# Cosine self-attention block, then windowed-attention layers with gated feed-forward

A Trainium2 kernel in raw Bass, and a series of changes to it. Each change is traced through the code, then its result is given.

The kernel treats NB sequences of 512 tokens: a first loop over NB normalizes them and runs full attention per head, and a loop over L layers then runs windowed attention on 128-token blocks and a gated feed-forward on whole sequences. TensorE writes eight PSUM banks, ScalarE and VectorE read them, GpSimd runs Newton steps and products in SBUF, and the sync queue loads weights. Most buffers, such as `st`, `fin`, `fT`, `fd` and `fh`, exist once and are refilled in each pass, so semaphores order readers before the next writer. A semaphore may start with a credit that the sync queue adds through `sp.sem_inc(s, credit)`, and `at(name, n)` adds that credit to the count that a wait asks for. The Trainium skill's page "PSUM — Partial Sum Buffer" states that VectorE and ScalarE queues are strict FIFO and that matmuls complete in program order, so one increment on the last instruction of a group covers the group.

## The inputs

The reference program's inputs, by name, type and shape:

~~~text
L0_attn_x: float32 [8, 512, 128]
L0_attn_w_qkv: float32 [128, 3072]
L0_attn_w_out: float32 [1024, 128]
L0_attn_b_out: float32 [128]
L0_attn_logit_scale: float32 [16, 1, 1]
L0_ffn_Wqkv: float32 [6, 128, 3072]
L0_ffn_q_scale: float32 [6, 64]
L0_ffn_k_scale: float32 [6, 64]
L0_ffn_Wo: float32 [6, 1024, 128]
L0_ffn_ln_g: float32 [6, 128]
L0_ffn_ln_b: float32 [6, 128]
L0_ffn_W1: float32 [6, 128, 682]
L0_ffn_b1: float32 [6, 682]
L0_ffn_W2: float32 [6, 341, 128]
L0_ffn_b2: float32 [6, 128]
~~~

## The kernel

This version passes the check below. Parts that the changes do not touch are left out, as marked.

~~~python
from contextlib import ExitStack
import numpy as np
import concourse.bass as bass
from concourse import mybir
P = 128
ALU = mybir.AluOpType
ACT = mybir.ActivationFunctionType
F32 = mybir.dt.float32
I32 = mybir.dt.int32
BF16 = mybir.dt.bfloat16
X = mybir.AxisListType.X
DIM = 128
H, DH = 16, 64
PAIRS = H // 2
INNER = H * DH
WIN = 32
KEYS = 2 * WIN
SEQ = 512
NU = SEQ // P
NW = P // WIN
QK_SCALE = 8.0
MAX_LOG_SCALE = float(np.log(1.0 / 0.01))
NORM_FLOOR = 1e-24
EPS = 1e-5
FH = int(DIM * 4 * 2 / 3)
CH = [P, P, FH - 2 * P]
NC = len(CH)
ONES_ROW = 96
NEG = -1e30
RS = 11
RS_POOL = 12
TILES = H * NU
def build(nc, x_in, consts, a_logit, a_bout, a_wqk, a_wv, a_wo, l_wqk, l_wv, l_wo, l_scale, l_w1, l_w2, l_small, out):
    NB = x_in.shape[0]
    L = l_w1.shape[0]
    NBLK = NB * NU
    x_dram = x_in.rearrange("b (k p) d -> p (b k) d", p=P)
    out_dram = out.rearrange("b (k p) d -> b p k d", p=P)
    with ExitStack() as ctx:
        def sb(name, shape, dt=F32):
            return ctx.enter_context(nc.sbuf_tensor(name, shape, dt))
        credits = {}
        def sem(name, credit=0):
            s = ctx.enter_context(nc.semaphore(name))
            credits[name] = (s, credit)
            return s
        def at(name, n):
            return n + credits[name][1]
        x = sb("x", [P, NBLK * DIM])
        acc = sb("acc", [P, NBLK * DIM])
        xin = sb("xin", [P, 2, DIM])
        xsT = sb("xsT", [P, WIN + SEQ + 1])
        xdup = sb("xdup", [P, NW, 2, KEYS])
        xw = sb("xw", [P, NU, NW, DIM])
        qk = sb("qk", [P, 2 * INNER])
        sq = sb("sq", [P, 2 * INNER])
        t12 = sb("t12", [P, 4 * INNER])
        qn = sb("qn", [P, 2 * INNER])
        qT = sb("qT", [P, PAIRS, P])
        kpad = sb("kpad", [P, H, WIN + SEQ])
        es = sb("es", [P, INNER])
        pn = sb("pn", [P, INNER])
        pT = sb("pT", [P, PAIRS, P])
        y = sb("y", [P, H, P])
        wqk = sb("wqk", [P, 2 * INNER])
        wv = sb("wv", [P, PAIRS, DIM])
        wo = sb("wo", [P, PAIRS, DIM])
        mh = sb("mh", [P, H, DIM])
        cst = sb("cst", [P, P + 2 * KEYS])
        tab = sb("tab", [P, 2, NU, 2, DH])
        tabl = sb("tabl", [P, 2, NU, 2, DH])
        qks = sb("qks", [P, 2, DH])
        mask = sb("mask", [P, 2, H // 2, KEYS], BF16)
        identb = sb("identb", [P, P], BF16)
        onesd = sb("onesd", [P, P])
        ss = sb("ss", [P, 2 * H])
        c15 = sb("c15", [P, 2 * H])
        rn = sb("rn", [P, 2 * H])
        rt = sb("rt", [P, 2 * H])
        mx = sb("mx", [P, H])
        den = sb("den", [P, H])
        rden = sb("rden", [P, H])
        sc = sb("sc", [P, H])
        boutb = sb("boutb", [P, DIM])
        st = sb("st", [P, NU, 6])
        agg = sb("agg", [P, NU, 2])
        mv = sb("mv", [P, NBLK, 2])
        av = sb("av", [P, NBLK])
        rstd = sb("rstd", [P, NBLK])
        artmp = sb("artmp", [P, NBLK])
        ass = sb("ass", [P, 2, 2 * H])
        arn = sb("arn", [P, 2, 2 * H])
        art = sb("art", [P, 2, 2 * H])
        amx = sb("amx", [P, 4])
        anm = sb("anm", [P, 4])
        aden = sb("aden", [P, 4])
        ardn = sb("ardn", [P, 4])
        w1 = sb("w1", [P, 2 * FH])
        w1s = sb("w1s", [P, 2 * FH])
        w2 = sb("w2", [P, NC, DIM])
        sm = sb("sm", [P, 2 + 2 * NC])
        b1s = sb("b1s", [P, 2 * NC])
        fh = sb("fh", [P, NC, SEQ])
        ident = cst[:, 0:P]
        t1 = t12[:, 0:2 * INNER]
        t2 = t12[:, 2 * INNER:4 * INNER]
        kflat = kpad[:].rearrange("p h c -> p (h c)")
        qTA = kflat[:, 0:PAIRS * SEQ].rearrange("p (h c) -> p h c", h=PAIRS)
        kTA = kflat[:, PAIRS * SEQ:2 * PAIRS * SEQ].rearrange("p (h c) -> p h c", h=PAIRS)
        pTA = t12[:].rearrange("p (s k q) -> p s k q", s=2, k=NU)
        eA = es[:].rearrange("p (s k) -> p s k", s=2)
        yA = y[:].rearrange("p h c -> p (h c)")
        xnb = pn[:, 0:SEQ]
        qkA, sqA = (qk[:], t1), (sq[:], t2)
        qnA = (qn[:], xw[:].rearrange("p u w d -> p (u w d)"))
        xnT = xsT[:, WIN:WIN + SEQ]
        fin = qk[:, 0:SEQ]
        fT = qk[:, SEQ:2 * SEQ]
        fdg = qk[:, 2 * SEQ:3 * SEQ]
        fd = sq[:, 0:SEQ]
        fsq = sq[:, SEQ:2 * SEQ]
        fxn = sq[:, 2 * SEQ:3 * SEQ]
        fg = t12[:, 0:2 * SEQ].rearrange("p (s c) -> p s c", s=2)
        ps = ctx.enter_context(nc.psum_tensor("ps", [P, 8 * 512], F32))
        def bank(n, w=1):
            return ps[:, 512 * n:512 * (n + w)]
        pool0, pool1, pool2, pool3 = bank(0, 2), bank(2, 2), bank(4, 2), bank(6, 2)
        ps_out, ps_x = bank(6), bank(7)
        sbank = (0, 1, 7)
        s_ld = sem("s_ld")
# ... lines 131 to 134 left out
        s_mask = sem("s_mask")
        s_row = sem("s_row")
        s_zero = sem("s_zero")
        s_sc = sem("s_sc")
        s_m = sem("s_m")
        s_msb = sem("s_msb")
        s_tab = sem("s_tab")
        s_rs = sem("s_rs")
        l_fl = sem("l_fl")
        l_gs = sem("l_gs")
        l_rs = sem("l_rs")
        a_st = sem("a_st")
        a_mv = sem("a_mv")
        a_mvc = sem("a_mvc", 1)
        a_xn = sem("a_xn")
        a_xcp = sem("a_xcp", 1)
        a_xt = sem("a_xt")
        a_xtsb = sem("a_xtsb")
        a_pj = sem("a_pj")
        a_qk = sem("a_qk", 1)
        a_sq = sem("a_sq")
        a_ss = sem("a_ss")
        a_fl = sem("a_fl")
        a_gs = sem("a_gs")
        a_rs = sem("a_rs")
        a_dev = sem("a_dev")
# ... lines 161 to 215 left out
        f_xt = sem("f_xt", 1)
        f_T = sem("f_T")
        f_mu = sem("f_mu")
        f_d = sem("f_d")
        f_sq = sem("f_sq")
        f_var = sem("f_var")
        f_dg = sem("f_dg")
        f_bc = sem("f_bc")
        f_xn = sem("f_xn", 1)
        f_u = sem("f_u", 1)
        f_g = sem("f_g")
        f_h = sem("f_h", 2)
        f_o = sem("f_o", 1)
        f_x = sem("f_x", 1)
        s_fin = sem("s_fin")
        s_out = sem("s_out")
        def keys(odd, u):
            rows = slice(odd * DH, (odd + 1) * DH)
            return (kpad[rows].rearrange("p (a s) c -> p a s c", s=2)[:, :, odd, WIN + u * P:WIN + (u + 1) * P],
                    pool1[rows].rearrange("p (h c) -> p h c", h=PAIRS))
        def layer_blocks(eng, l, turn):
            g0 = l * NBLK
            for c in (-3, -2, -1):
                turn(g0, 0, c, False)
            if NB > 1:
                with eng.Fori(0, NB - 1) as b:
                    for c in range(NU):
                        turn(g0 + b * NU, b * NU, c, False)
            for c in range(NU):
                turn(g0 + (NB - 1) * NU, (NB - 1) * NU, c, True)
        def stages(c, last):
            return [c + k >= 0 and (not last or c + k < NU) for k in range(4)]
        def slot(h):
            return h % 2 * PAIRS + h // 2
        def heads(ap, n):
            return ap.rearrange("p (h d) -> p h d", h=n)
        def newton(pool, done, count, root, half, tmp):
            for step in range(RS_POOL):
                to, a, b, op = ((tmp, root, root, ALU.mult), (tmp, tmp, half, ALU.mult),
                                (tmp, c15[:], tmp, ALU.subtract), (root, root, tmp, ALU.mult))[step % 4]
                if step:
                    pool.wait_ge(done, count * RS_POOL + step)
                nc.gpsimd.tensor_tensor(to, a, b, op).then_inc(done, 1)
        def rsqrt(src, dst, tmp, calls, pre, const):
            steps = [0]
            def link(ins):
                steps[0] += 1
                ins.then_inc(s_rs, 1)
                if steps[0] < RS:
                    nc.vector.wait_ge(s_rs, calls * RS + steps[0])
            link(nc.vector.tensor_scalar(src[1], src[0], const, None, pre))
            v = src[1]
            link(nc.vector.tensor_scalar(dst.bitcast(I32), v.bitcast(I32), -0.5, float(0x5F3759DF), ALU.mult, ALU.add))
            for _ in range(3):
                link(nc.vector.scalar_tensor_tensor(out=tmp, in0=dst, scalar=-0.5, in1=dst, op0=ALU.mult, op1=ALU.mult))
                link(nc.vector.tensor_tensor(tmp, tmp, v, ALU.mult))
                link(nc.vector.scalar_tensor_tensor(out=dst, in0=tmp, scalar=1.5, in1=dst, op0=ALU.add, op1=ALU.mult))
        block = ctx.enter_context(nc.Block())
        @block.sync
        def _(sp):
            for s, credit in credits.values():
                if credit:
                    sp.sem_inc(s, credit)
            sp.dma_start(cst[:], consts[:, 0:P + 2 * KEYS]).then_inc(s_ld, 16)
            sp.dma_start(sc[:], a_logit.partition_broadcast(P)).then_inc(s_ld, 16)
            sp.dma_start(boutb[:], a_bout.partition_broadcast(P)).then_inc(s_ld, 16)
            sp.dma_start(tab[:].rearrange("p a b c d -> p (a b c d)"), consts[:, P + 2 * KEYS:]).then_inc(s_ld, 16)
            for b in range(NB):
                sp.dma_start(acc[:, b * SEQ:(b + 1) * SEQ].rearrange("p (k d) -> p k d", k=NU),
                             x_dram[:, b * NU:(b + 1) * NU, :]).then_inc(s_ld, 16)
            def attention_weights(wqk_dram, wv_dram, wo_dram):
                sp.dma_start(wqk[:], wqk_dram).then_inc(s_wa, 16)
                sp.dma_start(wv[:].rearrange("p h d -> p (h d)"), wv_dram).then_inc(s_wa, 16)
                sp.dma_start(wo[:].rearrange("p h d -> p (h d)"), wo_dram).then_inc(s_wa, 16)
            def layer_row(ap, l):
                return ap[bass.ds(l, 1)].rearrange("a p n -> (a p) n")
            def layer_attention_weights(l):
                attention_weights(layer_row(l_wqk, l), layer_row(l_wv, l), layer_row(l_wo, l))
            def ffn_weights(l):
                sp.dma_start(w1[:], layer_row(l_w1, l)).then_inc(s_wf, 16)
                sp.dma_start(w2[:].rearrange("p c d -> p (c d)"), layer_row(l_w2, l)).then_inc(s_wf, 16)
                sp.dma_start(sm[:], layer_row(l_small, l)).then_inc(s_wf, 16)
                sp.dma_start(qks[:].rearrange("p a d -> p (a d)"),
                             l_scale[bass.ds(l, 1)].rearrange("a n -> (a n)").partition_broadcast(P)).then_inc(s_wqs, 16)
            attention_weights(a_wqk, a_wv, a_wo)
            ffn_weights(0)
            sp.wait_ge(a_pj, 2 * NBLK)
            sp.wait_ge(s_m, 1)
            layer_attention_weights(0)
            if L > 1:
                with sp.Fori(1, L) as l:
                    sp.wait_ge(l_pk, l * NBLK)
                    layer_attention_weights(l)
                    sp.wait_ge(f_x, at("f_x", l * NB))
                    ffn_weights(l)
            with sp.Fori(0, NB) as b:
                sp.wait_ge(s_fin, b + 1)
                sp.dma_start(out_dram[bass.ds(b, 1)].rearrange("b p k d -> p (b k) d"),
                             x[:, bass.ds(b * SEQ, SEQ)].rearrange("p (k d) -> p k d", k=NU)).then_inc(s_out, 16)
            sp.wait_ge(s_out, 16 * NB)
        @block.gpsimd
        def _(pool):
            nc.gpsimd.memset(onesd[:], 1.0 / DIM).then_inc(s_avg, 1)
            nc.gpsimd.memset(c15[:], 1.5).then_inc(s_avg, 1)
            pool.wait_ge(s_avg, 2)
            with pool.Fori(0, NB) as b:
                pool.wait_ge(a_xn, b + 1)
                nc.gpsimd.tensor_copy(x[:, bass.ds(b * SEQ, SEQ)], xnb).then_inc(a_xcp, 1)
                for u in range(NU):
                    g = b * NU + u
                    pool.wait_ge(a_gs, g + 1)
                    newton(pool, a_rs, g, arn[:, u % 2], ass[:, u % 2], art[:, u % 2])
            pool.wait_ge(a_acc, at("a_acc", NB))
            nc.gpsimd.memset(xsT[:], 0.0).then_inc(s_zero, 1)
            nc.gpsimd.memset(kpad[:], 0.0).then_inc(s_zero, 1)
            def turn(g, lb, c, last):
                has = stages(c, last)
                if has[2]:
                    n = c + 2
                    for i in range(2):
                        half = slice(i * INNER, (i + 1) * INNER)
                        pool.wait_ge(l_rp, at("l_rp", (g + n) * 2 + (i + 1)))
                        rotated = nc.gpsimd.tensor_tensor(t1[:, half], t1[:, half], t2[:, half], ALU.add)
                    rotated.then_inc(l_rot, 1)
                    pool.wait_ge(l_rot, g + (n + 1))
                    pool.wait_ge(l_gs, g + (n + 1))
                    newton(pool, l_rs, g + n, rn[:], ss[:], rt[:])
                if has[1]:
                    n = c + 1
                    pool.wait_ge(l_rd, g + (n + 1))
                    pool.wait_ge(l_pt, at("l_pt", g + n))
                    nc.gpsimd.tensor_tensor(heads(pn[:], H), heads(es[:], H),
                                            rden[:].unsqueeze(2).to_broadcast([P, H, KEYS]), ALU.mult).then_inc(l_p, 1)
            with pool.Fori(0, L) as l:
                layer_blocks(pool, l, turn)
        @block.scalar
        def _(act):
# ... lines 353 to 360 left out
            with act.Fori(0, NB) as b:
# ... lines 362 to 379 left out
                for n in range(TILES + 2 * NU):
# ... lines 381 to 387 left out
                    if 1 <= n <= TILES:
# ... lines 389 to 393 left out
                        act.activation(pTA[:, h % 2, :, qb * P:(qb + 1) * P],
                                       bank(2 + m % 2).rearrange("p (k q) -> p k q", k=NU), ACT.Copy).then_inc(a_ptsb, 1)
                    if n >= 2 * NU and n % NU == 0:
                        h = n // NU - 2
                        act.wait_ge(a_y, b * H + (h + 1))
                        act.activation(yA[:, (h % 2) * SEQ:(h % 2 + 1) * SEQ], bank(4 + h % 2), ACT.Copy).then_inc(a_ysb, 1)
            def windows(u):
                a = xsT[:, u * P:u * P + KEYS]
                return bass.AP(a.tensor, a.offset, [list(a.ap[0]), [WIN, NW], [1, KEYS]])
            def copy_y(count, odd, done_y, copied, src):
                act.wait_ge(done_y, count)
                act.activation(y[:].rearrange("p (a s) (w q) -> p s w a q", s=2, w=NW)[:, odd],
                               src.rearrange("p (w a q) -> p w a q", w=NW, a=PAIRS), ACT.Copy).then_inc(copied, 1)
            def turn(g, lb, c, last):
                has = stages(c, last)
                if has[3]:
                    n = c + 3
                    act.wait_ge(l_xt, at("l_xt", g + (n - 1)))
                    act.activation(xin[:, n % 2], x[:, bass.ds((lb + n) * DIM, DIM)], ACT.Copy).then_inc(l_xin, 1)
                if has[2]:
                    n = c + 2
# ... lines 415 to 463 left out
                if has[1]:
                    n = c + 1
                    act.wait_ge(l_sub, at("l_sub", g + (n + 1)))
                    act.activation(es[:], es[:], ACT.Exp, scale=QK_SCALE).then_inc(l_e, 1)
            def ffn_in(n, b):
                act.wait_ge(f_xt, at("f_xt", n))
                act.activation(fin, x[:, bass.ds(b * SEQ, SEQ)], ACT.Copy).then_inc(f_in, 1)
            def ffn_copy(n):
                act.wait_ge(f_xt, at("f_xt", n + 1))
                act.activation(fT[0:DH, :], bank(0)[0:DH, :], ACT.Copy)
                act.activation(fT[DH:P, 1:SEQ], bank(0)[DH:P, 0:SEQ - 1], ACT.Copy).then_inc(f_T, 1)
            def ffn_square(n):
                act.wait_ge(f_d, n + 1)
                act.activation(fsq, fd, ACT.Square).then_inc(f_sq, 1)
            def ffn_gelu(n, c):
                act.wait_ge(f_u, at("f_u", n * NC + (c + 1)))
                act.wait_ge(f_h, at("f_h", n * NC + (c - 1)))
                act.activation(fg[0:CH[c], c % 2], bank((5, 7, 5)[c])[0:CH[c], :], ACT.Gelu,
                               bias=b1s[0:CH[c], NC + c:NC + c + 1]).then_inc(f_g, 1)
            act.wait_ge(s_zero, 2)
            act.wait_ge(a_xcp, at("a_xcp", NB))
            with act.Fori(0, L) as l:
                act.wait_ge(f_x, at("f_x", l * NB))
                layer_blocks(act, l, turn)
                act.wait_ge(l_x, at("l_x", (l + 1) * NBLK))
                ffn_in(l * NB, 0)
                act.wait_ge(f_xt, at("f_xt", l * NB + 1))
                act.activation(fT[DH:P, 0:1], xsT[DH:P, 0:1], ACT.Copy)
                ffn_copy(l * NB)
                ffn_in(l * NB + 1, 1)
                ffn_square(l * NB)
                ffn_copy(l * NB + 1)
                ffn_in(l * NB + 2, 2)
                act.wait_ge(f_bs, l + 1)
                def ffn_turn(n, b, ahead):
                    ffn_gelu(n, 0)
                    if ahead >= 1:
                        ffn_square(n + 1)
                    ffn_gelu(n, 1)
                    ffn_gelu(n, 2)
                    if ahead >= 2:
                        ffn_copy(n + 2)
                    if ahead >= 3:
                        ffn_in(n + 3, b + 3)
                with act.Fori(0, NB - 3) as b:
                    ffn_turn(l * NB + b, b, 3)
                for ahead in (2, 1, 0):
                    ffn_turn(l * NB + (NB - 1 - ahead), NB - 1 - ahead, ahead)
        @block.vector
        def _(dve):
            def fold(n):
                dve.wait_ge(s_m, n + 1)
                nc.vector.tensor_copy(mh[:].rearrange("p h d -> p (h d)"), bank(2, 4)).then_inc(s_msb, 1)
            dve.wait_ge(s_ld, 16 * (4 + NB))
            nc.vector.tensor_scalar(sc[:], sc[:], MAX_LOG_SCALE, None, ALU.min).then_inc(s_sc, 1)
            nc.vector.memset(fh[DH:P, NC - 1], 0.0).then_inc(s_row, 1)
            dve.wait_ge(s_row, 1)
            nc.vector.memset(fh[ONES_ROW:ONES_ROW + 1, NC - 1], 1.0).then_inc(s_row, 1)
            fold(0)
            dve.wait_ge(s_sc, 2)
            with dve.Fori(0, NB) as b:
                for u in range(NU):
                    if u == 0:
                        dve.wait_ge(a_mvc, at("a_mvc", b))
                    stat = nc.vector.bn_stats(st[:, u], acc[:, bass.ds(b * SEQ + u * P, P)])
                stat.then_inc(a_st, 1)
                dve.wait_ge(a_st, b + 1)
                nc.vector.memset(rt[:, 0:NU], 0.0)
                for u in range(NU):
                    stat = nc.vector.bn_aggr(agg[:, u], st[:, u])
                stat.then_inc(a_mv, 1)
                dve.wait_ge(a_mv, at("a_mv", b + 1))
                nc.vector.tensor_copy(mv[:, bass.ds(b * NU, NU)], agg[:]).then_inc(a_mvc, 1)
            dve.wait_ge(a_mvc, at("a_mvc", NB))
            rsqrt((mv[:, :, 1], av[:]), rstd[:], artmp[:], 0, ALU.add, EPS)
            dve.wait_ge(s_rs, RS)
            with dve.Fori(0, NB) as b:
                tokens = acc[:, bass.ds(b * SEQ, SEQ)]
                dve.wait_ge(a_xcp, at("a_xcp", b))
                nc.vector.tensor_tensor(heads(xnb, NU), heads(tokens, NU),
                                        mv[:, bass.ds(b * NU, NU), 0:1].to_broadcast([P, NU, DIM]), ALU.subtract).then_inc(a_dev, 1)
                dve.wait_ge(a_dev, b + 1)
                nc.vector.tensor_tensor(heads(xnb, NU), heads(xnb, NU),
                                        rstd[:, bass.ds(b * NU, NU)].unsqueeze(2).to_broadcast([P, NU, DIM]),
                                        ALU.mult).then_inc(a_xn, 1)
                def norms(u):
                    g = b * NU + u
                    half = ass[:, u % 2]
                    dve.wait_ge(a_sq, g + 1)
                    nc.vector.tensor_reduce(half, heads(sqA[u % 2], 2 * H), X, ALU.add).then_inc(a_ss, 1)
                    dve.wait_ge(a_ss, g + 1)
                    nc.vector.tensor_scalar(half, half, NORM_FLOOR, 0.5, ALU.max, ALU.mult).then_inc(a_fl, 1)
                    dve.wait_ge(a_fl, g + 1)
                    nc.vector.tensor_scalar(arn[:, u % 2].bitcast(I32), half.bitcast(I32), -0.5,
                                            float(0x5F3759DF - (1 << 22)), ALU.mult, ALU.add).then_inc(a_gs, 1)
                def normalize(u):
                    g, v = b * NU + u, u % 2
                    dve.wait_ge(a_rs, (g + 1) * RS_POOL)
                    dve.wait_ge(a_t, at("a_t", (g - 1) * 2))
                    nc.vector.tensor_tensor(heads(qnA[v], 2 * H), heads(qkA[v], 2 * H),
                                            arn[:, v].unsqueeze(2).to_broadcast([P, 2 * H, DH]), ALU.mult).then_inc(a_qn, 1)
                for u in range(0, NU, 2):
                    norms(u)
# ... lines 567 to 571 left out
                for n in range(TILES + 1):
                    if n < TILES:
                        h, i = n // NU, n % 4
                        dve.wait_ge(a_s, b * TILES + (n + 1))
                        nc.vector.tensor_reduce(amx[:, i:i + 1], bank(sbank[n % 3]), X, ALU.max).then_inc(a_mx, 1)
                        dve.wait_ge(a_mx, b * TILES + (n + 1))
                        nc.vector.tensor_scalar(anm[:, i:i + 1], amx[:, i:i + 1], sc[:, h:h + 1], -1.0,
# ... lines 579 to 591 left out
            FIRST = 1
            def scale_tables(l):
                dve.wait_ge(s_wqs, (l + 1) * 16)
                nc.vector.tensor_tensor(tabl[:, 0].rearrange("p b c d -> p b (c d)"), tab[:, 0].rearrange("p b c d -> p b (c d)"),
                                        qks[:].rearrange("p c d -> p (c d)").unsqueeze(1).to_broadcast([P, NU, 2 * DH]),
                                        ALU.mult)
                for lo, hi in ((0, DH // 2), (DH // 2, 0)):
                    t = nc.vector.tensor_tensor(tabl[:, 1, :, :, lo:lo + DH // 2], tab[:, 1, :, :, lo:lo + DH // 2],
                                                qks[:, :, hi:hi + DH // 2].unsqueeze(1).to_broadcast([P, NU, 2, DH // 2]),
                                                ALU.mult)
                t.then_inc(s_tab, 1)
                dve.wait_ge(s_tab, l + 1)
            def turn(g, lb, c, last):
                has = stages(c, last)
                def odd_keys(n):
                    dve.wait_ge(l_tk, at("l_tk", g + (n + 1)))
                    nc.vector.tensor_copy(*keys(1, n % NU)).then_inc(l_kT2, 1)
# ... lines 609 to 648 left out
                if has[0]:
                    n = c
                    dve.wait_ge(l_o, at("l_o", g + (n + 1)))
                    xb = x[:, bass.ds((lb + n) * DIM, DIM)]
                    nc.vector.tensor_tensor(xb, xb, ps_out[:, 0:DIM], ALU.add).then_inc(l_x, 1)
                if has[2]:
                    n = c + 2
                    dve.wait_ge(l_rs, (g + (n + 1)) * RS_POOL)
                    dve.wait_ge(l_tk, at("l_tk", g + n))
                    nc.vector.tensor_tensor(heads(qn[:], 2 * H), heads(t1, 2 * H),
                                            rn[:].unsqueeze(2).to_broadcast([P, 2 * H, DH]), ALU.mult).then_inc(l_qn, 1)
            def ffn_bias(l):
                dve.wait_ge(s_wf, (l + 1) * 48)
                nc.vector.tensor_scalar(w1s[:], w1[:], sm[:, 0:1], None, ALU.mult).then_inc(f_w, 1)
                dve.wait_ge(f_b, l + 1)
                for half in range(2):
                    c0 = half * NC
                    nc.vector.tensor_tensor(b1s[:, c0:c0 + NC - 1], sm[:, 2 + c0:1 + c0 + NC], bank(1)[:, c0:c0 + NC - 1], ALU.add)
                    last = nc.vector.tensor_tensor(b1s[0:CH[-1], c0 + NC - 1:c0 + NC], sm[0:CH[-1], 1 + c0 + NC:2 + c0 + NC],
                                                   bank(1)[0:CH[-1], c0 + NC - 1:c0 + NC], ALU.add)
                last.then_inc(f_bs, 1)
                dve.wait_ge(f_bs, l + 1)
            def ffn_deviation(n):
                dve.wait_ge(f_mu, n + 1)
                dve.wait_ge(f_xn, at("f_xn", n))
                nc.vector.tensor_tensor(fd, fT, bank(1), ALU.subtract).then_inc(f_d, 1)
            def ffn_rstd(n):
                dve.wait_ge(f_var, n + 1)
                rsqrt((bank(2)[:, 0:NU], ss[:, 0:NU]), rn[:, 0:NU], rt[:, 0:NU], n + FIRST, ALU.add, EPS)
                dve.wait_ge(s_rs, (n + (FIRST + 1)) * RS)
                for k in range(NU):
                    dg = nc.vector.tensor_scalar(fdg[:, k * P:(k + 1) * P], ident, rn[:, k:k + 1], float(DIM),
                                                 ALU.mult, ALU.mult)
                dg.then_inc(f_dg, 1)
            def ffn_norm(n):
                dve.wait_ge(f_bc, n + 1)
                dve.wait_ge(f_u, at("f_u", n * NC))
                nc.vector.tensor_tensor(fxn, fd, bank(3), ALU.mult).then_inc(f_xn, 1)
            def ffn_gate(n, c):
                dve.wait_ge(f_g, n * NC + (c + 1))
                if c == 0:
                    dve.wait_ge(f_o, at("f_o", n))
                nc.vector.scalar_tensor_tensor(out=fh[0:CH[c], c], in0=bank((4, 6, 4)[c])[0:CH[c], :],
                                               scalar=b1s[0:CH[c], c:c + 1], in1=fg[0:CH[c], c % 2],
                                               op0=ALU.add, op1=ALU.mult).then_inc(f_h, 1)
            def ffn_add(n, b):
                dve.wait_ge(f_o, at("f_o", n + 1))
                xb = x[:, bass.ds(b * SEQ, SEQ)]
                nc.vector.tensor_tensor(xb, xb, bank(6), ALU.add).then_inc(f_x, 1)
            with dve.Fori(0, L) as l:
                fold(l + 1)
                scale_tables(l)
                layer_blocks(dve, l, turn)
                n0 = l * NB
                ffn_bias(l)
                ffn_deviation(n0)
                ffn_rstd(n0)
                ffn_norm(n0)
                if NB > 1:
                    with dve.Fori(0, NB - 1) as b:
                        n = l * NB + b
                        ffn_deviation(n + 1)
                        ffn_gate(n, 0)
                        ffn_gate(n, 1)
                        ffn_rstd(n + 1)
                        ffn_gate(n, 2)
                        ffn_norm(n + 1)
                        ffn_add(n, b)
                for c in range(NC):
                    ffn_gate(l * NB + (NB - 1), c)
                ffn_add(l * NB + (NB - 1), NB - 1)
            dve.wait_ge(f_x, at("f_x", L * NB))
            with dve.Fori(0, NB) as b:
                xb = x[:, bass.ds(b * SEQ, SEQ)]
                nc.vector.tensor_tensor(xb, xb, acc[:, bass.ds(b * SEQ, SEQ)], ALU.add).then_inc(s_fin, 1)
        @block.tensor
        def _(pe):
            def fold(n):
                pe.wait_ge(s_wa, (n + 1) * 48)
                for h in range(H):
                    rows = slice(h % 2 * DH, (h % 2 + 1) * DH)
                    to = slot(h)
                    m = nc.tensor.matmul(bank(2 + to // 4)[:, to % 4 * DIM:(to % 4 + 1) * DIM], wv[rows, h // 2], wo[rows, h // 2],
                                         start=True, stop=True)
                m.then_inc(s_m, 1)
            def project(src, i, pool):
                for s in range(2):
                    m = nc.tensor.matmul(pool[:, s * 512:(s + 1) * 512], src,
                                         wqk[:, i * INNER + s * 512:i * INNER + (s + 1) * 512], start=True, stop=True)
                return m
            def transposes(i, pool, src):
                for a in range(PAIRS):
                    t = nc.tensor.transpose(pool[:, a * P:(a + 1) * P], src[:, i * INNER + a * P:i * INNER + (a + 1) * P], ident)
                return t
            pe.wait_ge(s_ld, 16 * (4 + NB))
            pe.wait_ge(s_avg, 1)
            pe.wait_ge(s_mask, 3)
            pe.wait_ge(s_row, 2)
            fold(0)
            pe.wait_ge(s_msb, 1)
            with pe.Fori(0, NB) as b:
                pe.wait_ge(a_xn, b + 1)
                for u in range(NU):
                    t = nc.tensor.transpose(ps_x[:, u * P:(u + 1) * P], xnb[:, u * P:(u + 1) * P], ident)
                t.then_inc(a_xt, 1)
                pe.wait_ge(a_xtsb, b + 1)
# ... lines 755 to 767 left out
                def scores(n):
                    h, qb = n // NU, n % NU
                    rows = slice(h % 2 * DH, (h % 2 + 1) * DH)
                    if n >= 3:
                        pe.wait_ge(a_e, b * TILES + (n - 2))
                    nc.tensor.matmul(bank(sbank[n % 3]), qTA[rows, h // 2, qb * P:(qb + 1) * P], kTA[rows, h // 2, :],
                                     start=True, stop=True).then_inc(a_s, 1)
                scores(0)
                scores(1)
                for n in range(TILES + 2 * NU + 1):
# ... lines 778 to 795 left out
                    if 0 <= h < H:
# ... lines 797 to 800 left out
                        if h == H - 1 and k == NU - 1:
                            m.then_inc(a_o, 1)
            def turn(g, lb, c, last):
                has = stages(c, last)
                if has[2]:
# ... lines 806 to 863 left out
                if has[3]:
                    n = c + 3
                    pe.wait_ge(l_xin, g + (n + 1))
                    pe.wait_ge(l_xwsb, at("l_xwsb", g + n))
                    nc.tensor.transpose(ps_x[:, 0:P], xin[:, n % 2], ident).then_inc(l_xt, 1)
                if has[0]:
                    n = c
# ... lines 871 to 876 left out
                if has[0]:
# ... lines 878 to 880 left out
                    for odd in range(2):
                        if odd:
                            pe.wait_ge(l_y1sb, at("l_y1sb", g + (n + 1)))
                        for h in range(odd, H, 2):
                            m = nc.tensor.matmul(ps_out[:, 0:DIM], y[:, h], mh[:, slot(h)], start=(h == 0), stop=(h == H - 1))
                    m.then_inc(l_o, 1)
            def windows_times(odd, n, pool):
                rows = slice(odd * KEYS, (odd + 1) * KEYS)
                for w in range(NW):
                    m = nc.tensor.matmul(pool[:, w * PAIRS * WIN:(w + 1) * PAIRS * WIN], xw[rows, n % NU, w],
                                         pT[rows, :, w * WIN:(w + 1) * WIN], start=True, stop=True)
                return m
            def ffn_transpose(n):
                pe.wait_ge(f_in, n + 1)
                for k in range(NU):
                    t = nc.tensor.transpose(bank(0)[:, k * P:(k + 1) * P], fin[:, k * P:(k + 1) * P], ident)
                t.then_inc(f_xt, 1)
            def ffn_mean(n):
                pe.wait_ge(f_T, n + 1)
                nc.tensor.matmul(bank(1), onesd[:], fT, start=True, stop=True).then_inc(f_mu, 1)
            def ffn_variance(n):
                pe.wait_ge(f_sq, n + 1)
                for k in range(NU):
                    m = nc.tensor.matmul(bank(2)[:, k:k + 1], fsq[:, k * P:(k + 1) * P], onesd[:, 0:1], start=True, stop=True)
                m.then_inc(f_var, 1)
            def ffn_spread(n):
                pe.wait_ge(f_dg, n + 1)
                nc.tensor.matmul(bank(3), onesd[:], fdg, start=True, stop=True).then_inc(f_bc, 1)
            def ffn_up(n, c):
                if c == 0:
                    pe.wait_ge(f_xn, at("f_xn", n + 1))
                elif c == 1:
                    pe.wait_ge(f_x, at("f_x", n))
                else:
                    pe.wait_ge(f_h, at("f_h", n * NC + 1))
                for half in range(2):
                    m = nc.tensor.matmul(bank((4, 6, 4)[c] + half)[0:CH[c], :],
                                         w1s[:, half * FH + c * P:half * FH + c * P + CH[c]], fxn, start=True, stop=True)
                m.then_inc(f_u, 1)
            def ffn_down(n):
                pe.wait_ge(f_h, at("f_h", n * NC + NC))
                for k in range(NU):
                    for c in range(NC):
                        rows = P if c < NC - 1 else ONES_ROW + 1
                        m = nc.tensor.matmul(bank(6)[:, k * DIM:(k + 1) * DIM], fh[0:rows, c, k * P:(k + 1) * P],
                                             w2[0:rows, c], start=(c == 0), stop=(c == NC - 1))
                m.then_inc(f_o, 1)
            with pe.Fori(0, L) as l:
                fold(l + 1)
                pe.wait_ge(s_msb, l + 2)
                layer_blocks(pe, l, turn)
                pe.wait_ge(l_x, at("l_x", (l + 1) * NBLK))
                pe.wait_ge(s_wf, (l + 1) * 48)
                pe.wait_ge(f_w, l + 1)
                for half in range(2):
                    for c in range(NC):
                        col = half * NC + c
                        m = nc.tensor.matmul(bank(1)[0:CH[c], col:col + 1],
                                             w1[:, half * FH + c * P:half * FH + c * P + CH[c]], sm[:, 1:2], start=True, stop=True)
                m.then_inc(f_b, 1)
                pe.wait_ge(f_bs, l + 1)
                ffn_transpose(l * NB)
                ffn_mean(l * NB)
                ffn_transpose(l * NB + 1)
                ffn_variance(l * NB)
                ffn_spread(l * NB)
                def ffn_turn(n, ahead):
                    ffn_up(n, 0)
                    if ahead >= 1:
                        ffn_mean(n + 1)
                    ffn_up(n, 1)
                    if ahead >= 1:
                        ffn_variance(n + 1)
                    ffn_up(n, 2)
                    if ahead >= 2:
                        ffn_transpose(n + 2)
                    if ahead >= 1:
                        ffn_spread(n + 1)
                    ffn_down(n)
                with pe.Fori(0, NB - 2) as b:
                    ffn_turn(l * NB + b, 2)
                for ahead in (1, 0):
                    ffn_turn(l * NB + (NB - 1 - ahead), ahead)
def constants():
    q = np.arange(P)[:, None]
    key = np.arange(KEYS)[None, :]
    inside = (q % WIN <= key) & (key <= q % WIN + WIN)
    first = inside & ((q >= WIN) | (key >= WIN))
    masks = [np.where(m, 0.0, NEG) for m in (first, inside)]
    half = np.arange(0, DH, 2, dtype=np.float32)
    inv_freq = (np.float32(1.0) / np.float32(10000.0) ** (half / np.float32(DH))).astype(np.float32)
    t = np.arange(SEQ, dtype=np.float32)
    freqs = t[:, None] * inv_freq[None, :]
    freqs = np.concatenate([freqs, freqs], -1)
    base = (half + np.float32(0.4 * DH)) / np.float32(1.4 * DH)
    scale = base[None, :] ** ((t - SEQ // 2) / np.float32(WIN // 2))[:, None]
    scale = np.concatenate([scale, scale], -1)
    sign = np.where(np.arange(DH) < DH // 2, -1.0, 1.0)
    cos, sin = np.cos(freqs), np.sin(freqs) * sign
    tables = np.stack([np.stack([cos * scale, cos / scale], 1), np.stack([sin * scale, sin / scale], 1)])
    tables = tables.reshape(2, NU, P, 2, DH).transpose(2, 0, 1, 3, 4).reshape(P, -1)
    return np.ascontiguousarray(np.concatenate([np.eye(P)] + masks + [tables], 1).astype(np.float32))
def pairs_of_heads(w):
    lead = w.shape[:-2]
    n = w.shape[-1]
    w = w.reshape(*lead, PAIRS, P, n)
    return np.ascontiguousarray(np.moveaxis(w, -3, -2)).reshape(*lead, P, PAIRS * n)
def kernel(**inputs):
    import concourse.bacc as bacc
    from concourse.bass_utils import run_bass_kernel_spmd
    get = {k: np.asarray(v) for k, v in inputs.items()}
    x_in = get["L0_attn_x"]
    wqkv_a, wqkv = get["L0_attn_w_qkv"], get["L0_ffn_Wqkv"]
    L = wqkv.shape[0]
    w2 = get["L0_ffn_W2"]
    w2p = np.zeros((L, NC * P, DIM), np.float32)
    w2p[:, 0:FH] = w2
    w2p[:, (NC - 1) * P + ONES_ROW] = get["L0_ffn_b2"]
    small = np.zeros((L, P, 2 + 2 * NC), np.float32)
    small[:, :, 0] = get["L0_ffn_ln_g"]
# ... lines 1001 to 1023 left out
    aps = {k: nc.dram_tensor(f"in_{k}", v.shape, F32, kind="ExternalInput").ap() for k, v in arrays.items()}
    out = nc.dram_tensor("out_0_dram", x_in.shape, F32, kind="ExternalOutput").ap()
# ... lines 1026 to 1029 left out
~~~

## The check

Each version is built for the chip and then run in the instruction-level simulator with its race detector on. The run must end, and the outputs must be finite and agree with the reference within bounds. A version can fail by a data race (a PSUM bank conflict among them), a semaphore race, a deadlock, NaN or inf, wrong values, a read of memory that it has not written, or a refusal by the build. The simulator fills memory that was never written with NaN and refuses most reads of bytes that still belong to an earlier tile.

## Change 1, to the kernel above

~~~diff
--- before.py
+++ after.py
@@ -83,7 +83,6 @@
         sc = sb("sc", [P, H])
         boutb = sb("boutb", [P, DIM])
         st = sb("st", [P, NU, 6])
-        agg = sb("agg", [P, NU, 2])
         mv = sb("mv", [P, NBLK, 2])
         av = sb("av", [P, NBLK])
         rstd = sb("rstd", [P, NBLK])
@@ -490,25 +489,26 @@
                 act.wait_ge(f_xt, at("f_xt", l * NB + 1))
                 act.activation(fT[DH:P, 0:1], xsT[DH:P, 0:1], ACT.Copy)
                 ffn_copy(l * NB)
-                ffn_in(l * NB + 1, 1)
+                if NB > 1:
+                    ffn_in(l * NB + 1, 1)
                 ffn_square(l * NB)
-                ffn_copy(l * NB + 1)
-                ffn_in(l * NB + 2, 2)
                 act.wait_ge(f_bs, l + 1)
-                def ffn_turn(n, b, ahead):
+                def ffn_turn(n, b, more, further):
+                    if more:
+                        ffn_copy(n + 1)
                     ffn_gelu(n, 0)
-                    if ahead >= 1:
+                    if more:
                         ffn_square(n + 1)
                     ffn_gelu(n, 1)
+                    if further:
+                        ffn_in(n + 2, b + 2)
                     ffn_gelu(n, 2)
-                    if ahead >= 2:
-                        ffn_copy(n + 2)
-                    if ahead >= 3:
-                        ffn_in(n + 3, b + 3)
-                with act.Fori(0, NB - 3) as b:
-                    ffn_turn(l * NB + b, b, 3)
-                for ahead in (2, 1, 0):
-                    ffn_turn(l * NB + (NB - 1 - ahead), NB - 1 - ahead, ahead)
+                if NB > 2:
+                    with act.Fori(0, NB - 2) as b:
+                        ffn_turn(l * NB + b, b, True, True)
+                if NB > 1:
+                    ffn_turn(l * NB + (NB - 2), NB - 2, True, False)
+                ffn_turn(l * NB + (NB - 1), NB - 1, False, False)
         @block.vector
         def _(dve):
             def fold(n):
@@ -524,17 +524,15 @@
             with dve.Fori(0, NB) as b:
                 for u in range(NU):
                     if u == 0:
-                        dve.wait_ge(a_mvc, at("a_mvc", b))
+                        dve.wait_ge(a_mv, at("a_mv", b))
                     stat = nc.vector.bn_stats(st[:, u], acc[:, bass.ds(b * SEQ + u * P, P)])
                 stat.then_inc(a_st, 1)
                 dve.wait_ge(a_st, b + 1)
                 nc.vector.memset(rt[:, 0:NU], 0.0)
                 for u in range(NU):
-                    stat = nc.vector.bn_aggr(agg[:, u], st[:, u])
+                    stat = nc.vector.bn_aggr(mv[:, bass.ds(b * NU + u, 1)].rearrange("p a s -> p (a s)"), st[:, u])
                 stat.then_inc(a_mv, 1)
-                dve.wait_ge(a_mv, at("a_mv", b + 1))
-                nc.vector.tensor_copy(mv[:, bass.ds(b * NU, NU)], agg[:]).then_inc(a_mvc, 1)
-            dve.wait_ge(a_mvc, at("a_mvc", NB))
+            dve.wait_ge(a_mv, at("a_mv", NB))
             rsqrt((mv[:, :, 1], av[:]), rstd[:], artmp[:], 0, ALU.add, EPS)
             dve.wait_ge(s_rs, RS)
             with dve.Fori(0, NB) as b:
@@ -709,8 +707,8 @@
                         n = l * NB + b
                         ffn_deviation(n + 1)
                         ffn_gate(n, 0)
+                        ffn_rstd(n + 1)
                         ffn_gate(n, 1)
-                        ffn_rstd(n + 1)
                         ffn_gate(n, 2)
                         ffn_norm(n + 1)
                         ffn_add(n, b)
@@ -890,12 +888,11 @@
                     m = nc.tensor.matmul(pool[:, w * PAIRS * WIN:(w + 1) * PAIRS * WIN], xw[rows, n % NU, w],
                                          pT[rows, :, w * WIN:(w + 1) * WIN], start=True, stop=True)
                 return m
-            def ffn_transpose(n):
+            def ffn_mean(n):
                 pe.wait_ge(f_in, n + 1)
                 for k in range(NU):
                     t = nc.tensor.transpose(bank(0)[:, k * P:(k + 1) * P], fin[:, k * P:(k + 1) * P], ident)
                 t.then_inc(f_xt, 1)
-            def ffn_mean(n):
                 pe.wait_ge(f_T, n + 1)
                 nc.tensor.matmul(bank(1), onesd[:], fT, start=True, stop=True).then_inc(f_mu, 1)
             def ffn_variance(n):
@@ -939,28 +936,23 @@
                                              w1[:, half * FH + c * P:half * FH + c * P + CH[c]], sm[:, 1:2], start=True, stop=True)
                 m.then_inc(f_b, 1)
                 pe.wait_ge(f_bs, l + 1)
-                ffn_transpose(l * NB)
                 ffn_mean(l * NB)
-                ffn_transpose(l * NB + 1)
                 ffn_variance(l * NB)
                 ffn_spread(l * NB)
-                def ffn_turn(n, ahead):
-                    ffn_up(n, 0)
-                    if ahead >= 1:
+                if NB > 1:
+                    with pe.Fori(0, NB - 1) as b:
+                        n = l * NB + b
                         ffn_mean(n + 1)
-                    ffn_up(n, 1)
-                    if ahead >= 1:
+                        ffn_up(n, 0)
                         ffn_variance(n + 1)
-                    ffn_up(n, 2)
-                    if ahead >= 2:
-                        ffn_transpose(n + 2)
-                    if ahead >= 1:
+                        ffn_up(n, 1)
+                        ffn_up(n, 2)
                         ffn_spread(n + 1)
-                    ffn_down(n)
-                with pe.Fori(0, NB - 2) as b:
-                    ffn_turn(l * NB + b, 2)
-                for ahead in (1, 0):
-                    ffn_turn(l * NB + (NB - 1 - ahead), ahead)
+                        ffn_down(n)
+                n = l * NB + (NB - 1)
+                for c in range(NC):
+                    ffn_up(n, c)
+                ffn_down(n)
 def constants():
     q = np.arange(P)[:, None]
     key = np.arange(KEYS)[None, :]
~~~

The change has bn_aggr write mv directly, with waits on a_mv in place of a_mvc, and reorders the feed-forward turns, merging ffn_transpose into ffn_mean, moving ffn_copy, ffn_in and ffn_rstd. Two things are to be checked: whether every wait on a_mv, from the first pass on, validly orders bn_stats and rsqrt after bn_aggr, and whether the reordered turns neither deadlock nor overwrite fin, fT or a bank still in use.

The four `bn_stats` calls of pass b write `st`; the four `bn_aggr` calls read it and write `mv`, and the last adds 1 to `a_mv`, which has no credit. `dve.wait_ge(a_mv, at("a_mv", b))` asks 0 in pass 0, when `st` is unused, and later b, so pass b - 1 has read `st`. `at("a_mv", NB)` puts `rsqrt` behind all NB passes.

In turn n, `ffn_mean(n + 1)` needs `ffn_in(n + 1)`, issued before the turn, and `ffn_copy(n + 1)`, whose one wait is on the transposes' `f_xt`. `ffn_rstd(n + 1)` needs `ffn_variance(n + 1)`, that needs `ffn_square(n + 1)`, and that needs `ffn_up(n, 0)` and `ffn_deviation(n + 1)`, both issued earlier. No circle forms.

`ffn_in(n + 2, b + 2)` waits until n + 2 transpose groups have read `fin`. `ffn_copy(n + 1)` follows `ffn_square(n)`, whose `f_d` wait shows `ffn_deviation(n)` done with `fT` and bank(1). `ffn_mean(n)` waited on `f_T`, so bank(0) was copied out, and `ffn_spread(n)` waited on `f_dg`, so `ffn_rstd(n)` has read bank(2).

Verdict: it passes the check.

Result: the version passed the check.

## Change 2, to the kernel above

~~~diff
--- before.py
+++ after.py
@@ -100,7 +100,7 @@
         w2 = sb("w2", [P, NC, DIM])
         sm = sb("sm", [P, 2 + 2 * NC])
         b1s = sb("b1s", [P, 2 * NC])
-        fh = sb("fh", [P, NC, SEQ])
+        fh = sb("fh", [P, 2, NC, SEQ])
         ident = cst[:, 0:P]
         t1 = t12[:, 0:2 * INNER]
         t2 = t12[:, 2 * INNER:4 * INNER]
@@ -225,8 +225,8 @@
         f_u = sem("f_u", 1)
         f_g = sem("f_g")
         f_h = sem("f_h", 2)
-        f_o = sem("f_o", 1)
-        f_x = sem("f_x", 1)
+        f_o = sem("f_o", 2)
+        f_x = sem("f_x", 2)
         s_fin = sem("s_fin")
         s_out = sem("s_out")
         def keys(odd, u):
@@ -516,9 +516,9 @@
                 nc.vector.tensor_copy(mh[:].rearrange("p h d -> p (h d)"), bank(2, 4)).then_inc(s_msb, 1)
             dve.wait_ge(s_ld, 16 * (4 + NB))
             nc.vector.tensor_scalar(sc[:], sc[:], MAX_LOG_SCALE, None, ALU.min).then_inc(s_sc, 1)
-            nc.vector.memset(fh[DH:P, NC - 1], 0.0).then_inc(s_row, 1)
+            nc.vector.memset(fh[DH:P, :, NC - 1], 0.0).then_inc(s_row, 1)
             dve.wait_ge(s_row, 1)
-            nc.vector.memset(fh[ONES_ROW:ONES_ROW + 1, NC - 1], 1.0).then_inc(s_row, 1)
+            nc.vector.memset(fh[ONES_ROW:ONES_ROW + 1, :, NC - 1], 1.0).then_inc(s_row, 1)
             fold(0)
             dve.wait_ge(s_sc, 2)
             with dve.Fori(0, NB) as b:
@@ -684,11 +684,11 @@
                 dve.wait_ge(f_bc, n + 1)
                 dve.wait_ge(f_u, at("f_u", n * NC))
                 nc.vector.tensor_tensor(fxn, fd, bank(3), ALU.mult).then_inc(f_xn, 1)
-            def ffn_gate(n, c):
+            def ffn_gate(n, parity, c):
                 dve.wait_ge(f_g, n * NC + (c + 1))
                 if c == 0:
-                    dve.wait_ge(f_o, at("f_o", n))
-                nc.vector.scalar_tensor_tensor(out=fh[0:CH[c], c], in0=bank((4, 6, 4)[c])[0:CH[c], :],
+                    dve.wait_ge(f_o, at("f_o", n - 1))
+                nc.vector.scalar_tensor_tensor(out=fh[0:CH[c], parity, c], in0=bank((4, 6, 4)[c])[0:CH[c], :],
                                                scalar=b1s[0:CH[c], c:c + 1], in1=fg[0:CH[c], c % 2],
                                                op0=ALU.add, op1=ALU.mult).then_inc(f_h, 1)
             def ffn_add(n, b):
@@ -704,18 +704,24 @@
                 ffn_deviation(n0)
                 ffn_rstd(n0)
                 ffn_norm(n0)
-                if NB > 1:
-                    with dve.Fori(0, NB - 1) as b:
-                        n = l * NB + b
+                def ffn_turn(b, parity, first=False, last=False):
+                    n = l * NB + b
+                    if not last:
                         ffn_deviation(n + 1)
-                        ffn_gate(n, 0)
-                        ffn_gate(n, 1)
+                    ffn_gate(n, parity, 0)
+                    ffn_gate(n, parity, 1)
+                    if not last:
                         ffn_rstd(n + 1)
-                        ffn_gate(n, 2)
+                    ffn_gate(n, parity, 2)
+                    if not last:
                         ffn_norm(n + 1)
-                        ffn_add(n, b)
-                for c in range(NC):
-                    ffn_gate(l * NB + (NB - 1), c)
+                    if not first:
+                        ffn_add(n - 1, b - 1)
+                ffn_turn(0, 0, first=True)
+                with dve.Fori(0, NB // 2 - 1) as pair:
+                    ffn_turn(pair * 2 + 1, 1)
+                    ffn_turn(pair * 2 + 2, 0)
+                ffn_turn(NB - 1, 1, last=True)
                 ffn_add(l * NB + (NB - 1), NB - 1)
             dve.wait_ge(f_x, at("f_x", L * NB))
             with dve.Fori(0, NB) as b:
@@ -910,19 +916,19 @@
                 if c == 0:
                     pe.wait_ge(f_xn, at("f_xn", n + 1))
                 elif c == 1:
-                    pe.wait_ge(f_x, at("f_x", n))
+                    pe.wait_ge(f_x, at("f_x", n - 1))
                 else:
                     pe.wait_ge(f_h, at("f_h", n * NC + 1))
                 for half in range(2):
                     m = nc.tensor.matmul(bank((4, 6, 4)[c] + half)[0:CH[c], :],
                                          w1s[:, half * FH + c * P:half * FH + c * P + CH[c]], fxn, start=True, stop=True)
                 m.then_inc(f_u, 1)
-            def ffn_down(n):
-                pe.wait_ge(f_h, at("f_h", n * NC + NC))
+            def ffn_down(n, parity, done):
+                pe.wait_ge(f_h, at("f_h", done))
                 for k in range(NU):
                     for c in range(NC):
                         rows = P if c < NC - 1 else ONES_ROW + 1
-                        m = nc.tensor.matmul(bank(6)[:, k * DIM:(k + 1) * DIM], fh[0:rows, c, k * P:(k + 1) * P],
+                        m = nc.tensor.matmul(bank(6)[:, k * DIM:(k + 1) * DIM], fh[0:rows, parity, c, k * P:(k + 1) * P],
                                              w2[0:rows, c], start=(c == 0), stop=(c == NC - 1))
                 m.then_inc(f_o, 1)
             with pe.Fori(0, L) as l:
@@ -944,7 +950,8 @@
                 ffn_transpose(l * NB + 1)
                 ffn_variance(l * NB)
                 ffn_spread(l * NB)
-                def ffn_turn(n, ahead):
+                def ffn_turn(b, parity, ahead, first=False):
+                    n = l * NB + b
                     ffn_up(n, 0)
                     if ahead >= 1:
                         ffn_mean(n + 1)
@@ -954,13 +961,18 @@
                     ffn_up(n, 2)
                     if ahead >= 2:
                         ffn_transpose(n + 2)
+                    if not first:
+                        ffn_down(n - 1, 1 - parity, n * NC + 2)
                     if ahead >= 1:
                         ffn_spread(n + 1)
-                    ffn_down(n)
-                with pe.Fori(0, NB - 2) as b:
-                    ffn_turn(l * NB + b, 2)
-                for ahead in (1, 0):
-                    ffn_turn(l * NB + (NB - 1 - ahead), ahead)
+                ffn_turn(0, 0, 2, first=True)
+                with pe.Fori(0, NB // 2 - 2) as pair:
+                    ffn_turn(pair * 2 + 1, 1, 2)
+                    ffn_turn(pair * 2 + 2, 0, 2)
+                ffn_turn(NB - 3, 1, 2)
+                ffn_turn(NB - 2, 0, 1)
+                ffn_turn(NB - 1, 1, 0)
+                ffn_down(l * NB + (NB - 1), 1, (l + 1) * NB * NC)
 def constants():
     q = np.arange(P)[:, None]
     key = np.arange(KEYS)[None, :]
~~~

The change gives fh two halves chosen by parity, runs ffn_down and ffn_add one turn later, and raises the credits of f_o and f_x to two. Two things are to be checked: whether bank(6) passes between ffn_up, ffn_gate, ffn_down and ffn_add without overlap or deadlock, and whether each half of fh is refilled only after the ffn_down that reads it has finished.

In a middle turn n, `ffn_up(n, 1)` writes bank(6) once `f_x` counts n - 1 adds, so `ffn_add(n - 2)` has read it. `ffn_gate(n, parity, 1)` reads it, `ffn_down(n - 1, 1 - parity, n * NC + 2)` writes it behind that gate, and `ffn_add(n - 1, b - 1)` reads it at the end of VectorE's turn.

After the last turn, TensorE runs `ffn_down(l * NB + (NB - 1), 1, (l + 1) * NB * NC)`. Its one wait counts gates, and the last gate counted is chunk 2 of block NB - 1. VectorE issues `ffn_add` for block NB - 2 behind that very gate. When the gate completes, `f_h` releases the matmuls into bank(6) while the add still reads its 512 columns. The last `f_x` wait on TensorE asked for NB - 2 adds in layer 0, and this add is number NB - 1.

For `fh`, `at("f_o", n - 1)` counts n - 1 downs, the last of them `ffn_down(n - 2)` on the same half, so each refill is ordered. The Trainium skill's PSUM page calls two engines on one bank and quadrant at once a collision.

Verdict: it fails with a data race.

Result: the version failed with a data race.

~~~text
PsumBankConflict: PSUM bank conflict (core 0): DVE READ(ps) and the earlier PE WRITE(ps) both use PSUM bank 6, partitions 0-31, and nothing orders them: the earlier instruction is PE instruction #7428 and engine DVE is only synchronized with PE instructions through #7418. Two engines may not access one 2048-byte PSUM bank within the same 32-partition quadrant at the same time, reads included and whether or not their bytes overlap (here partitions 0-127 on PE and 0-127 on DVE): the bank is one single-ported RAM per partition and the hardware does not arbitrate. On trn2 the NEFF runs to completion and NRT reports TRAINIUM_NC_ERROR_TYPE_PSUM_COLLISION (NRT_EXEC_COMPLETED_WITH_ERR, code 1004), a colliding read can return corrupted data and a colliding Activation or DVE write is mostly dropped; measured for every pairing of a PE write, an Activation read or write and a DVE read or write in one block, clean across quadrants and across banks. Order the two with a semaphore wait, or put them on different banks. (neuron-cc's scheduler fences such pairs, in a pass concourse does not run; Tile serializes the accesses to each PSUM bank.)
[cut]
~~~

## Change 3, on top of change 1

~~~diff
--- before.py
+++ after.py
@@ -83,6 +83,7 @@
         sc = sb("sc", [P, H])
         boutb = sb("boutb", [P, DIM])
         st = sb("st", [P, NU, 6])
+        agg = sb("agg", [P, NU, 2])
         mv = sb("mv", [P, NBLK, 2])
         av = sb("av", [P, NBLK])
         rstd = sb("rstd", [P, NBLK])
@@ -224,8 +225,8 @@
         f_u = sem("f_u", 1)
         f_g = sem("f_g")
         f_h = sem("f_h", 2)
-        f_o = sem("f_o", 1)
-        f_x = sem("f_x", 1)
+        f_o = sem("f_o", 2)
+        f_x = sem("f_x", 2)
         s_fin = sem("s_fin")
         s_out = sem("s_out")
         def keys(odd, u):
@@ -524,15 +525,17 @@
             with dve.Fori(0, NB) as b:
                 for u in range(NU):
                     if u == 0:
-                        dve.wait_ge(a_mv, at("a_mv", b))
+                        dve.wait_ge(a_mvc, at("a_mvc", b))
                     stat = nc.vector.bn_stats(st[:, u], acc[:, bass.ds(b * SEQ + u * P, P)])
                 stat.then_inc(a_st, 1)
                 dve.wait_ge(a_st, b + 1)
                 nc.vector.memset(rt[:, 0:NU], 0.0)
                 for u in range(NU):
-                    stat = nc.vector.bn_aggr(mv[:, bass.ds(b * NU + u, 1)].rearrange("p a s -> p (a s)"), st[:, u])
+                    stat = nc.vector.bn_aggr(agg[:, u], st[:, u])
                 stat.then_inc(a_mv, 1)
-            dve.wait_ge(a_mv, at("a_mv", NB))
+                dve.wait_ge(a_mv, at("a_mv", b + 1))
+                nc.vector.tensor_copy(mv[:, bass.ds(b * NU, NU)], agg[:]).then_inc(a_mvc, 1)
+            dve.wait_ge(a_mvc, at("a_mvc", NB))
             rsqrt((mv[:, :, 1], av[:]), rstd[:], artmp[:], 0, ALU.add, EPS)
             dve.wait_ge(s_rs, RS)
             with dve.Fori(0, NB) as b:
~~~

The change routes bn_aggr through agg again, with a copy to mv that signals a_mvc, and raises the starting credits of f_o and f_x from one to two. Two things are to be checked: whether every wait on f_o and f_x still stands for the same number of finished ffn_down and ffn_add calls, and whether a_mv and a_mvc order all accesses to st, agg and mv.

The printed waits on `f_o` are `at("f_o", n)` in `ffn_gate` and `at("f_o", n + 1)` in `ffn_add`. Those on `f_x` are `at("f_x", n)` in `ffn_up`, `at("f_x", l * NB)` on the sync and scalar queues and `at("f_x", L * NB)` on VectorE. Each takes its credit from `credits`, and `sp.sem_inc(s, credit)` adds the same 2 to the semaphore. `ffn_gate(n, 0)` therefore asks n + 2, which is the credit plus n finished `ffn_down` calls. `ffn_up(n, 1)` asks n + 2, the credit plus n finished `ffn_add` calls. At n = 0 both ask 2, which the credit supplies.

In pass b of the statistics loop, `a_st` at b + 1 puts `bn_aggr` behind `bn_stats`, and `a_mv`, without credit, at b + 1 puts the `tensor_copy` behind all four `bn_aggr` calls. The copy adds 1 to `a_mvc`, whose credit is 1. Pass b begins at `a_mvc` = b + 1, so copy b - 1 has read `agg`, and the aggregation before it has read `st`. `rsqrt` waits for NB + 1, all NB copies into `mv`.

Verdict: it passes the check.

Result: the version passed the check.
